# A change to a kernel

A Trainium2 kernel in Tile for eight cores. Each change is traced through the code before it is run; then its result is given, and at the end why.

## The inputs

From the reference program:

~~~python
kernel_name = 'mk_seq_postln_d1_jaxref_r8_4d3ddc'
~~~

The reference program's inputs, by name, type and shape, before any split over the cores:

~~~text
L0_attn_x: bfloat16 [16, 512, 128]
L0_attn_Wq: bfloat16 [128, 128]
L0_attn_Wk: bfloat16 [128, 128]
L0_attn_Wv: bfloat16 [128, 128]
L0_attn_Wo: bfloat16 [128, 128]
L0_attn_bo: bfloat16 [128]
L0_ffn_gamma: bfloat16 [128]
L0_ffn_beta: bfloat16 [128]
L0_ffn_Wg: bfloat16 [8, 128]
L0_ffn_W1: bfloat16 [8, 128, 512]
L0_ffn_b1: bfloat16 [8, 512]
L0_ffn_W2: bfloat16 [8, 512, 128]
L0_ffn_b2: bfloat16 [8, 128]
~~~

## The kernel

This version passes the check below.

~~~python
from contextlib import ExitStack
import ml_dtypes
import numpy as np
import concourse.bass as bass
import concourse.tile as tile
from concourse import mybir
from concourse.libnrt import (
    PhysicalAddress,
    get_dma_mask_from_physical,
    logical_to_physical_core_id,
)
BF = mybir.dt.bfloat16
F32 = mybir.dt.float32
ALU = mybir.AluOpType
ACT = mybir.ActivationFunctionType
AX = mybir.AxisListType
ET = mybir.EngineType
_N_CORES = 8
EPS = 1e-5
NB, S, D = 2, 512, 128
H, HD = 16, 8
E, F = 8, 512
def input_shard_spec():
    return {"L0_attn_x": (("core_a", "core_b", "hbm"), None, None)}
def _const_tables():
    p = np.arange(128)
    ident = np.eye(128, dtype=np.float32)
    maskv = (p[:, None] // 32 == np.arange(32)[None, :] // 8).astype(np.float32)
    tri = (np.arange(32)[None, :] >= p[:, None] % 32).astype(np.float32)
    maskk = np.repeat(((p[:, None] % 32) // 8 == np.arange(4)[None, :]), 32, axis=1).astype(np.float32)
    return np.concatenate([ident, maskk, maskv, tri], axis=1).astype(ml_dtypes.bfloat16)
UNITS = [[0]] + [[i, 16 - i] for i in range(1, 8)] + [[8]]
STEPS = [(kbs, pr) for kbs in UNITS for pr in range(2)]
SCALE = float(1.0 / np.sqrt(8.0))
def kernel(tc: tile.TileContext, ins: dict, outs: list) -> None:
    nc = tc.nc
    cbf_d = nc.inline_tensor(_const_tables(), name="cbf")
    with ExitStack() as ctx:
        _body(tc, nc, ctx, ins, outs[0], cbf_d)
def _body(tc, nc, ctx, ins, out, cbf_d):
    x = ins["L0_attn_x"]
    V, P, A, T = nc.vector, nc.gpsimd, nc.scalar, nc.tensor
    const = ctx.enter_context(tc.sbuf_pool(name="const", bufs=1))
    work = ctx.enter_context(tc.sbuf_pool(name="work", bufs=2))
    ptp = ctx.enter_context(tc.sbuf_pool(name="ptp", bufs=9))
    hp = ctx.enter_context(tc.sbuf_pool(name="hp", bufs=3))
    drp = ctx.enter_context(tc.tile_pool(name="drp", bufs=2, space=bass.MemoryType.DRAM))
    ps_m = ctx.enter_context(tc.psum_pool(name="ps_m", bufs=2))
    actx = ctx.enter_context(ExitStack())
    ps_sc = actx.enter_context(tc.psum_pool(name="ps_sc", bufs=2, reuse_waits="tile"))
    ps_nd = actx.enter_context(tc.psum_pool(name="ps_nd", bufs=1, reuse_waits="tile"))
    ctx.enter_context(tc.manual_schedule())
    x_sb = [const.tile([128, 4, D], BF, name=f"x_sb{b}") for b in range(NB)]
    cbf = const.tile([128, 320], BF, name="cbf_sb")
    wq = const.tile([128, 128], BF, name="wq")
    wk = const.tile([128, 128], BF, name="wk")
    wv = const.tile([128, 128], BF, name="wv")
    wo = const.tile([128, 128], BF, name="wo")
    nc.sync.dma_start(out=x_sb[0][:], in_=x[0].rearrange("(p t) d -> p t d", t=4))
    A.dma_start(out=cbf[:], in_=cbf_d[:])
    nc.sync.dma_start(out=wk[:], in_=ins["L0_attn_Wk"][:])
    A.dma_start(out=wq[:], in_=ins["L0_attn_Wq"][:])
    nc.sync.dma_start(out=wv[:], in_=ins["L0_attn_Wv"][:])
    nc.sync.dma_start(out=x_sb[1][:], in_=x[1].rearrange("(p t) d -> p t d", t=4))
    nc.sync.dma_start(out=wo[:], in_=ins["L0_attn_Wo"][:])
    ident = cbf[:, 0:128]
    maskk = cbf[:, 128:256].rearrange("p (j c) -> p j c", j=4)
    maskv = cbf[:, 256:288]
    tri = cbf[:, 288:320]
    dummy = const.tile([128, 512], BF, name="dummy")
    V.memset(dummy[:], 0.0)
    warm = const.tile([128, 1], F32, name="warm")
    V.memset(warm[:], 0.0)
    A.activation(warm[:], warm[:], ACT.Exp)
    nhalf = const.tile([128, 8], F32, name="nhalf")
    P.memset(nhalf[:], -0.5)
    econst = const.tile([128, 32], F32, name="econst")
    P.memset(econst[:], float(np.e))
    bo_bc = const.tile([128, D], BF, name="bo_bc")
    P.dma_start(out=bo_bc[:], in_=ins["L0_attn_bo"][:].partition_broadcast(128))
    gam = const.tile([128, 1], BF, name="gam")
    bet = const.tile([128, 1], BF, name="bet")
    P.dma_start(out=gam[:], in_=ins["L0_ffn_gamma"][:].rearrange("(d o) -> d o", o=1))
    P.dma_start(out=bet[:], in_=ins["L0_ffn_beta"][:].rearrange("(d o) -> d o", o=1))
    wg = const.tile([8, 128], BF, name="wg")
    P.dma_start(out=wg[:], in_=ins["L0_ffn_Wg"][:])
    b1sb = const.tile([32, 128], BF, name="b1sb")
    P.dma_start(out=b1sb[:], in_=ins["L0_ffn_b1"].rearrange("e (c p) -> (e c) p", p=128))
    b2sb = const.tile([8, 128], BF, name="b2sb")
    P.dma_start(out=b2sb[:], in_=ins["L0_ffn_b2"][:])
    w1 = const.tile([128, E, F], BF, name="w1")
    w2 = const.tile([128, E, 4, D], BF, name="w2")
    for e in range(0, E, 2):
        nc.sync.dma_start(out=w1[:, e:e + 2, :], in_=ins["L0_ffn_W1"][e:e + 2].rearrange("e d f -> d e f"))
        nc.sync.dma_start(out=w2[:, e:e + 2], in_=ins["L0_ffn_W2"][e:e + 2].rearrange("e (c p) d -> p e c d", p=128))
    xb = [const.tile([128, 4, D], F32, name=f"xb{b}") for b in range(NB)]
    qt = [const.tile([128, S], BF, name=f"qt{b}") for b in range(NB)]
    xt = [const.tile([128, S], BF, name=f"xt{b}") for b in range(NB)]
    kbd = [const.tile([128, 16, 4, 32], BF, name=f"kbd{b}") for b in range(NB)]
    vbd = [const.tile([128, 16, 4, 32], BF, name=f"vbd{b}") for b in range(NB)]
    wgt = const.tile([128, 8], BF, name="wgt")
    b1t = const.tile([128, 32], F32, name="b1t")
    gt = [const.tile([128, 4, 8], F32, name=f"gt{b}") for b in range(NB)]
    x2 = [const.tile([128, 4, D], F32, name=f"x2{b}") for b in range(NB)]
    xnt = [const.tile([128, S], BF, name=f"xnt{b}") for b in range(NB)]
    acc = [const.tile([128, 4, D], F32, name=f"acc{b}") for b in range(NB)]
    attnT = [const.tile([128, 16, 32], BF, name=f"attnT{b}") for b in range(NB)]
    mine = [const.tile([128, 4, D], BF, name=f"mine{b}") for b in range(NB)]
    recv = [const.tile([128, _N_CORES, 4, D], BF, name=f"recv{b}") for b in range(NB)]
    def prep_small():
        t = ps_m.tile([128, 512], BF, name="misc")
        T.transpose(t[:, 0:8], wg[:], ident[0:8, 0:8])
        T.transpose(t[:, 8:40], b1sb[:], ident[0:32, 0:32])
        V.tensor_copy(out=wgt[:], in_=t[:, 0:8])
        V.tensor_copy(out=b1t[:], in_=t[:, 8:40])
    def prep_xt(b):
        t = ps_m.tile([128, 4, 128], BF, name="misc")
        for i in range(4):
            T.transpose(t[:, i], x_sb[b][:, i, :], ident)
        V.tensor_copy(out=xt[b][:].rearrange("d (p t) -> d t p", t=4), in_=t[:])
    kt = [const.tile([128, 16, 32], BF, name=f"kt{b}") for b in range(NB)]
    def evac(eng, o, i):
        if eng is A:
            A.copy(out=o, in_=i)
        else:
            eng.tensor_copy(out=o, in_=i)
    def prep_k(b, eng):
        t = ps_m.tile([128, 512], F32, name="misc")
        T.matmul(t[:], wk[:], xt[b][:], start=True, stop=True)
        evac(eng, kt[b][:].rearrange("p k c -> p (k c)"), t[:])
    def prep_kbd(b, k4, eng):
        eng.tensor_tensor(out=kbd[b][:, k4 * 4:k4 * 4 + 4], in0=kt[b][:, k4 * 4:k4 * 4 + 4].unsqueeze(2).to_broadcast([128, 4, 4, 32]),
                          in1=maskk.unsqueeze(1).to_broadcast([128, 4, 4, 32]), op=ALU.mult)
    def prep_q(b, eng):
        t = ps_m.tile([128, 512], F32, name="misc")
        T.matmul(t[:], wq[:], xt[b][:], start=True, stop=True)
        evac(eng, qt[b][:], t[:])
    def prep_v(b, k4):
        t = ps_m.tile([128, 512], F32, name="misc")
        for i in range(4):
            kb = k4 * 4 + i
            for j in range(4):
                T.matmul(t[32 * j:32 * j + 32, i * 128:(i + 1) * 128], xt[b][:, kb * 32:kb * 32 + 32], wv[:],
                         start=True, stop=True, skip_group_check=True)
        V.tensor_tensor(out=vbd[b][:, k4 * 4:k4 * 4 + 4].rearrange("p k g c -> p (k g) c"),
                        in0=t[:].rearrange("p (a c) -> p a c", c=32),
                        in1=maskv.unsqueeze(1).to_broadcast([128, 16, 32]), op=ALU.mult)
    sct, ptt, ndt = {}, {}, {}
    def wid(kbs):
        return sum(512 - 32 * kb for kb in kbs)
    def att_s(b, n, fillw=0):
        kbs, pr = STEPS[n]
        sc = ps_sc.tile([128, 2, 512], F32, name="sc")
        if fillw:
            for gi in range(4):
                T.matmul(sc[32 * gi:32 * gi + 32, 0, 0:fillw], dummy[:, 0:32], dummy[:, 0:fillw], start=True, stop=True, skip_group_check=True)
        c0 = 0
        for kb in kbs:
            w = 512 - 32 * kb
            for gi in range(2):
                g = pr * 2 + gi
                T.matmul(sc[:, gi, c0:c0 + w], kbd[b][32 * g:32 * g + 32, kb].rearrange("p j c -> p (j c)"),
                         qt[b][32 * g:32 * g + 32, 32 * kb:512], start=True, stop=True)
            c0 += w
        pt = ptp.tile([128, 2, 512], BF, name="pt")
        A.activation(pt[:, :, 0:c0], sc[:, :, 0:c0], ACT.Exp, scale=SCALE)
        c0 = 0
        for kb in kbs:
            V.tensor_tensor(out=pt[:, :, c0:c0 + 32], in0=pt[:, :, c0:c0 + 32],
                            in1=tri.unsqueeze(1).to_broadcast([128, 2, 32]), op=ALU.mult)
            c0 += 512 - 32 * kb
        ptt[b, n] = pt
    def att_pv(b, u):
        kbs = UNITS[u]
        pts = [ptt.pop((b, 2 * u + pr)) for pr in range(2)]
        if b not in ndt:
            ndt[b] = [ps_nd.tile([128, S], F32, name=f"nd{i}") for i in range(2)]
        c0 = 0
        for kb in kbs:
            w = 512 - 32 * kb
            for half in range(2):
                for g in range(4):
                    dn = half ^ (g // 2)
                    lhs = maskv if dn else vbd[b][:, kb, g, :]
                    T.matmul(ndt[b][dn][32 * g:32 * g + 32, 32 * kb:512], lhs, pts[g // 2][:, g % 2, c0:c0 + w],
                             start=kb == 0, stop=kb == 8, skip_group_check=True)
            c0 += w
    rect, att_t, scr = {}, {}, {}
    def att_norm(b):
        num, den = ndt[b]
        dt_ = work.tile([128, 16, 4, 8], F32, name="dent")
        rc = work.tile([128, 16, 4], F32, name="rc")
        rec = work.tile([128, S], F32, name="rec")
        at = work.tile([128, 16, 32], BF, name="at")
        scr[b] = drp.tile([128, S], BF, name="scr")
        V.transpose(dt_[:].rearrange("p k j d -> p (k j d)"), den[:])
        yield
        V.reciprocal(rc[:], dt_[:, :, :, 0])
        V.transpose(rec[:].rearrange("p (k j d) -> p k j d", j=4, d=8), rc[:].unsqueeze(3).to_broadcast([128, 16, 4, 8]))
        yield
        V.tensor_tensor(out=at[:].rearrange("p i q -> p q i"), in0=num[:].rearrange("p (q i) -> p q i", i=16),
                        in1=rec[:].rearrange("p (q i) -> p q i", i=16), op=ALU.mult)
        nc.sync.dma_start(out=scr[b][:], in_=at[:].rearrange("p i q -> p (i q)"))
        src = scr[b][:].rearrange("(h d) (q c) -> d q h c", d=8, c=32)
        for i in range(8):
            eng = P if i % 3 == 2 else nc.sync
            eng.dma_start(out=attnT[b][i::8], in_=src[i])
        yield
    mvt = {}
    def ffn_pre(b):
        pj = ps_m.tile([128, 4, D], F32, name="misc")
        av = attnT[b][:].rearrange("p h c -> p (h c)")
        for t in range(4):
            T.matmul(pj[:, t], av[:, t::4], wo[:], start=True, stop=True)
        z = work.tile([128, 4, D], F32, name="z")
        V.tensor_tensor(out=z[:], in0=pj[:], in1=xb[b][:], op=ALU.add)
        yield
        st = work.tile([128, 4, 6], F32, name="st")
        mv = work.tile([128, 4, 2], F32, name="mv")
        for i in range(4):
            V.bn_stats(st[:, i], z[:, i])
        yield
        for i in range(4):
            V.bn_aggr(mv[:, i], st[:, i])
        vv = work.tile([128, 2, 4], F32, name="vv")
        V.tensor_scalar(vv[:, 0], mv[:, :, 1], EPS, None, op0=ALU.add)
        V.tensor_scalar(vv[:, 1], mv[:, :, 1], 1.0 + EPS, EPS * EPS, op0=ALU.mult, op1=ALU.add)
        rr = work.tile([128, 2, 4], F32, name="rr")
        P.tensor_tensor(out=rr[:], in0=vv[:], in1=nhalf[:].rearrange("p (a c) -> p a c", a=2), op=ALU.pow)
        yield
        yield
        yield
        xh = work.tile([128, 4, D], BF, name="xh")
        r1x2 = work.tile([128, 4], F32, name="r1x2")
        for i in range(2):
            V.tensor_scalar(xh[:, i], z[:, i], mv[:, i, 0:1], rr[:, 1, i:i + 1], op0=ALU.subtract, op1=ALU.mult)
        P.tensor_scalar(r1x2[:], rr[:, 0], 2.0, None, op0=ALU.mult)
        yield
        for i in range(2, 4):
            V.tensor_scalar(xh[:, i], z[:, i], mv[:, i, 0:1], rr[:, 1, i:i + 1], op0=ALU.subtract, op1=ALU.mult)
        yield
        t = ps_m.tile([128, 512], BF, name="misc")
        for i in range(4):
            T.transpose(t[:, i * 128:(i + 1) * 128], xh[:, i, :], ident)
        V.tensor_scalar(xnt[b][:], t[:], gam[:], bet[:], op0=ALU.mult, op1=ALU.add)
        yield
        yield
        lg = ps_m.tile([128, 4, 8], F32, name="misc")
        for i in range(4):
            T.matmul(lg[:, i], xnt[b][:, i * 128:(i + 1) * 128], wgt[:], start=True, stop=True)
        lgs = work.tile([128, 4, 8], F32, name="lgs")
        V.tensor_copy(out=lgs[:], in_=lg[:])
        m8 = work.tile([128, 4, 8], F32, name="m8")
        for i in range(4):
            V.max(m8[:, i], lgs[:, i])
        ex = work.tile([128, 4, 8], F32, name="ex")
        V.tensor_tensor(out=ex[:], in0=lgs[:], in1=m8[:, :, 0:1].to_broadcast([128, 4, 8]), op=ALU.subtract)
        P.tensor_tensor(out=ex[:], in0=econst[:].rearrange("p (a c) -> p a c", a=4), in1=ex[:], op=ALU.pow)
        for i in range(4):
            P.tensor_scalar(x2[b][:, i], z[:, i], mv[:, i, 0:1], r1x2[:, i:i + 1], op0=ALU.subtract, op1=ALU.mult)
        msk = work.tile([128, 4, 8], F32, name="msk")
        V.tensor_tensor(out=msk[:], in0=lgs[:], in1=m8[:, :, 1:2].to_broadcast([128, 4, 8]), op=ALU.is_ge)
        yield
        yield
        yield
        yield
        yield
        yield
        zs = work.tile([128, 4], F32, name="zs")
        V.tensor_reduce(zs[:], ex[:], axis=AX.X, op=ALU.add)
        V.tensor_tensor(out=ex[:], in0=ex[:], in1=msk[:], op=ALU.mult)
        ts = work.tile([128, 4], F32, name="ts")
        V.tensor_reduce(ts[:], ex[:], axis=AX.X, op=ALU.add)
        V.scalar_tensor_tensor(ts[:], zs[:], 1e-9, ts[:], op0=ALU.mult, op1=ALU.add)
        V.reciprocal(ts[:], ts[:])
        V.tensor_tensor(out=gt[b][:], in0=ex[:], in1=ts[:].unsqueeze(2).to_broadcast([128, 4, 8]), op=ALU.mult)
        gtb = work.tile([128, 4, 8], BF, name="gtb")
        V.tensor_copy(out=gtb[:], in_=gt[b][:])
        yield
        yield
        t = ps_m.tile([128, 512], BF, name="misc")
        for i in range(4):
            T.transpose(t[0:8, i * 128:(i + 1) * 128], gtb[:, i, :], ident)
        gtt = work.tile([8, S], BF, name="gtt")
        V.tensor_copy(out=gtt[:], in_=t[0:8, :])
        yield
        yield
        t = ps_m.tile([128, 4, D], F32, name="misc")
        for i in range(4):
            T.matmul(t[:, i], gtt[:, i * 128:(i + 1) * 128], b2sb[:], start=True, stop=True)
        V.tensor_tensor(out=acc[b][:], in0=t[:], in1=x2[b][:], op=ALU.add)
        yield
    htt = {}
    def moe_up(b, e, c):
        if c == 0:
            htt[b, e] = hp.tile([128, 4, S], BF, name="ht")
        ht = htt[b, e]
        hps = mpool[0].tile([128, 512], F32, name="hps")
        T.matmul(hps[:], w1[:, e, c * 128:(c + 1) * 128], xnt[b][:], start=True, stop=True)
        A.activation(ht[:, c], hps[:], ACT.Gelu_apprx_tanh, bias=b1t[:, e * 4 + c:e * 4 + c + 1])
    yt = {}
    def moe_down(b, e, i, late=False):
        ht = htt[b, e]
        if i == 0:
            yt[0] = mpool[1].tile([128, 4, D], F32, name="y")
        y = yt[0]
        for c in range(4):
            T.matmul(y[:, i], ht[:, c, i * 128:(i + 1) * 128], w2[:, e, c], start=c == 0, stop=c == 3)
        for k in (range(4) if i == 3 else ()) if not late else (i,):
            V.scalar_tensor_tensor(acc[b][:, k], y[:, k], gt[b][:, k, e:e + 1], acc[b][:, k], op0=ALU.mult, op1=ALU.add)
    def warmup(n, cols):
        for _ in range(n):
            T.matmul(wps[0][:, 0:cols], dummy[:, 0:128], dummy[:, 0:cols], start=True, stop=True, skip_group_check=True)
    def final_ln(b, lo=0, hi=4):
        n = hi - lo
        st = work.tile([128, 4, 6], F32, name="stf")
        mv = work.tile([128, 4, 2], F32, name="mvf")
        for i in range(lo, hi):
            V.bn_stats(st[:, i], acc[b][:, i])
        yield
        for i in range(lo, hi):
            V.bn_aggr(mv[:, i], st[:, i])
        v3 = work.tile([128, 4], F32, name="v3")
        V.tensor_scalar(v3[:, 0:n], mv[:, lo:hi, 1], EPS, None, op0=ALU.add)
        r3 = work.tile([128, 4], F32, name="r3")
        P.tensor_tensor(out=r3[:, 0:n], in0=v3[:, 0:n], in1=nhalf[:, 0:n], op=ALU.pow)
        yield
        yield
        yield
        for i in range(lo, hi):
            V.tensor_scalar(mine[b][:, i], acc[b][:, i], mv[:, i, 0:1], r3[:, i - lo:i - lo + 1], op0=ALU.subtract, op1=ALU.mult)
        yield
    def send(cc, b):
        recv_sem = cc.sems[b]
        for arm in tc.SwitchCoreId(engines=[ET.Pool, ET.SP], n=128):
            rank = arm.logical % 8
            root = logical_to_physical_core_id(arm.logical - rank, arm.node_id_4)
            ra = PhysicalAddress.from_phys(root, node_id=arm.node_id_4)
            if rank != 0:
                mask = get_dma_mask_from_physical(arm.pa.phys, root)
                cc.remote_dma(recv[b][:, rank], mine[b][:], remote_sem=recv_sem, pid=ra.pnc,
                              routing_id=ra.rid, dma_engine_mask=mask)
            else:
                if b == 0:
                    cc.wait_entry_barrier(synchronizes=[recv[0][:], recv[1][:]])
                o = out.rearrange("(r b) (p t) d -> b p r (t d)", b=NB, t=4)[b]
                nc.sync.dma_start(out=o[:, 0], in_=mine[b][:].rearrange("p t d -> p (t d)"))
                total = 0
                for r in range(1, 8):
                    src = logical_to_physical_core_id(arm.logical + r, arm.node_id_4)
                    total += bin(get_dma_mask_from_physical(src, root)).count("1")
                cc.wait_inc(recv_sem, total, acquire=[recv[b][:]])
                nc.sync.dma_start(out=o[:, 1:8], in_=recv[b][:, 1:8].rearrange("p r t d -> p r (t d)"))
    mpool = []
    order = [0, 3, 1, 2]
    def prep1():
        prep_small()
        yield
        prep_xt(1)
        yield
        prep_k(1, V)
        yield
        prep_q(1, V)
        for k4 in order:
            prep_kbd(1, k4, P)
        yield
        for k4 in order:
            prep_v(1, k4)
            yield
    ndt[0] = [ps_nd.tile([128, S], F32, name=f"nd{i}") for i in range(2)]
    wps = [ndt[0][0]]
    warmup(6, 512)
    prep_xt(0)
    warmup(1, 512)
    tk = ps_m.tile([128, 16, 32], F32, name="misc")
    tkf = tk[:].rearrange("p k c -> p (k c)")
    T.matmul(tkf, wk[:], xt[0][:], start=True, stop=True)
    V.tensor_tensor(out=kbd[0][:, 0:4], in0=tk[:, 0:4].unsqueeze(2).to_broadcast([128, 4, 4, 32]),
                    in1=maskk.unsqueeze(1).to_broadcast([128, 4, 4, 32]), op=ALU.mult)
    prep_q(0, A)
    A.copy(out=kt[0][:].rearrange("p k c -> p (k c)"), in_=tkf)
    warmup(2, 512)
    for k4 in order[1:]:
        prep_kbd(0, k4, P)
    for b in range(NB):
        P.tensor_tensor(out=xb[b][:], in0=x_sb[b][:], in1=bo_bc[:].unsqueeze(1).to_broadcast([128, 4, D]), op=ALU.add)
    jobs = []
    def tick():
        if jobs:
            try:
                next(jobs[0])
            except StopIteration:
                jobs.pop(0)
                tick()
    def idle(n):
        for _ in range(n):
            yield
    seq = [(b, n) for b in range(NB) for n in range(18)]
    pv = []
    for b, n in seq:
        att_s(b, n)
        if b == 0 and n < 4:
            prep_v(0, order[n])
        if n % 2 == 1:
            pv.append((b, n // 2))
        if (b, n) == (0, 5):
            jobs.append(prep1())
        if n % 2 == 1 and len(pv) > 1 and not (b, n) == (1, 3):
            att_pv(*pv.pop(0))
        if (b, n) == (1, 5):
            att_pv(*pv.pop(0))
        if (b, n) == (1, 1):
            jobs += [att_norm(0), idle(6), ffn_pre(0)]
        tick()
    while pv:
        att_pv(*pv.pop(0))
    for _ in att_norm(1):
        pass
    actx.close()
    mpool.append(ctx.enter_context(tc.psum_pool(name="ps_h", bufs=4, reuse_waits="tile")))
    mpool.append(ctx.enter_context(tc.psum_pool(name="ps_y", bufs=2, reuse_waits="tile")))
    ups = [(b, e, c) for b in range(NB) for e in range(E) for c in range(4)]
    for _ in range(6):
        moe_up(*ups.pop(0))
        tick()
    while jobs:
        tick()
    jobs += [idle(10), ffn_pre(1)]
    def moe(k):
        b, e, i = k // 32, (k // 4) % 8, k % 4
        if ups:
            moe_up(*ups.pop(0))
        moe_down(b, e, i, late=k >= 60)
        if k == 32:
            jobs.append(final_ln(0))
        tick()
    for k in range(56):
        moe(k)
    with tc.collective(replica_groups=[list(range(8))], shared_outs=[recv[0][:], recv[1][:]], sems=2) as cc:
        send(cc, 0)
        for k in range(56, 64):
            moe(k)
        for _ in final_ln(1):
            pass
        send(cc, 1)
~~~

## The check

Each version is built for the chip and then run in the instruction-level simulator with its race detector on. The run must end, and the outputs must be finite and agree with the reference within bounds. A version can fail by a data race, a semaphore race, a deadlock, NaN or inf, wrong values, a read of memory that it has not written, or a refusal by the build. The simulator fills memory that was never written with NaN and refuses most reads of bytes that still belong to an earlier tile. Tile gives a tile its slot at its first write; tiles of one tag take their slots in the order in which the code first writes them, while other ready work may be reordered; a deadlock over slots is found when the kernel is built.

## Change 1, to the kernel above

~~~diff
--- before.py
+++ after.py
@@ -164,12 +164,15 @@
             c0 += w
         pt = ptp.tile([128, 2, 512], BF, name="pt")
         A.activation(pt[:, :, 0:c0], sc[:, :, 0:c0], ACT.Exp, scale=SCALE)
+        ptt[b, n] = pt
+    def att_tri(b, n):
+        kbs, pr = STEPS[n]
+        pt = ptt[b, n]
         c0 = 0
         for kb in kbs:
             V.tensor_tensor(out=pt[:, :, c0:c0 + 32], in0=pt[:, :, c0:c0 + 32],
                             in1=tri.unsqueeze(1).to_broadcast([128, 2, 32]), op=ALU.mult)
             c0 += 512 - 32 * kb
-        ptt[b, n] = pt
     def att_pv(b, u):
         kbs = UNITS[u]
         pts = [ptt.pop((b, 2 * u + pr)) for pr in range(2)]
@@ -206,7 +209,7 @@
             eng = P if i % 3 == 2 else nc.sync
             eng.dma_start(out=attnT[b][i::8], in_=src[i])
         yield
-    mvt = {}
+    xdone = set()
     def ffn_pre(b):
         pj = ps_m.tile([128, 4, D], F32, name="misc")
         av = attnT[b][:].rearrange("p h c -> p (h c)")
@@ -243,6 +246,7 @@
         for i in range(4):
             T.transpose(t[:, i * 128:(i + 1) * 128], xh[:, i, :], ident)
         V.tensor_scalar(xnt[b][:], t[:], gam[:], bet[:], op0=ALU.mult, op1=ALU.add)
+        xdone.add(b)
         yield
         yield
         lg = ps_m.tile([128, 4, 8], F32, name="misc")
@@ -396,26 +400,30 @@
         for _ in range(n):
             yield
     seq = [(b, n) for b in range(NB) for n in range(18)]
-    pv = []
-    for b, n in seq:
-        att_s(b, n)
-        if b == 0 and n < 4:
-            prep_v(0, order[n])
-        if n % 2 == 1:
-            pv.append((b, n // 2))
-        if (b, n) == (0, 5):
+    vat = {0: 0, 1: 3, 4: 1, 6: 2}
+    for idx, (b, n) in enumerate(seq):
+        att_s(b, n, fillw=320 if n % 2 == 0 and idx else 0)
+        if b == 0 and n in vat:
+            prep_v(0, vat[n])
+        if (b, n) == (0, 7):
             jobs.append(prep1())
-        if n % 2 == 1 and len(pv) > 1 and not (b, n) == (1, 3):
-            att_pv(*pv.pop(0))
-        if (b, n) == (1, 5):
-            att_pv(*pv.pop(0))
+        tick()
+        if idx:
+            att_tri(*seq[idx - 1])
+        if n % 2 == 1 and idx > 1:
+            pb, pn = seq[idx - 2]
+            if (b, n) != (1, 3):
+                att_pv(pb, pn // 2)
         if (b, n) == (1, 1):
             jobs += [att_norm(0), idle(6), ffn_pre(0)]
-        tick()
-    while pv:
-        att_pv(*pv.pop(0))
+        if (b, n) == (1, 4):
+            att_pv(1, 0)
+    att_tri(*seq[-1])
+    att_pv(1, 8)
     for _ in att_norm(1):
         pass
+    while 0 not in xdone:
+        tick()
     actx.close()
     mpool.append(ctx.enter_context(tc.psum_pool(name="ps_h", bufs=4, reuse_waits="tile")))
     mpool.append(ctx.enter_context(tc.psum_pool(name="ps_y", bufs=2, reuse_waits="tile")))
@@ -423,7 +431,7 @@
     for _ in range(6):
         moe_up(*ups.pop(0))
         tick()
-    while jobs:
+    while len(jobs) > 0:
         tick()
     jobs += [idle(10), ffn_pre(1)]
     def moe(k):
~~~

### Trace

1. Hunks in order.
 - `att_s` / `att_tri`: the triangular mask on `pt` (pool `ptp`, 9 slots) moves to its own function, and `ptt[b, n]` is set before it.
 - `mvt` becomes `xdone`, and `xdone.add(b)` follows the write of `xnt[b]`.
 - Main loop: `fillw=320` on even steps after the first (writes `sc` bank 0). `prep_v(0, ...)` moves to n = 0, 1, 4, 6. `prep1` starts at (0,7). `tick()` comes before the mask and `att_pv`. The `pv` list is replaced by `seq[idx - 2]`, with `att_pv(1, 0)` at (1,4).
 - Tail: last mask, `att_pv(1, 8)`, and `while 0 not in xdone: tick()`.
 - `while jobs` becomes `while len(jobs) > 0`, which is the same test.

2. Names. `mvt` is used nowhere else in the printed kernel, and neither is `pv` outside the replaced loop. `xdone` is bound in `_body` before any generator runs. `ptt[b, n]` is set in `att_s(b, n)` and read by `att_tri` one iteration later, so the key must not be popped in between. At odd idx the pops are idx-3 and idx-2, while the mask handles idx-1. The key is present.

3. Is every `pt` masked before `att_pv` reads it? The mask for step m is emitted at idx = m+1.
 - idx 3 (0,3): `att_tri` on step 2, then `att_pv(0, 0)` pops steps 0 and 1, masked at idx 1 and 2.
 - idx 11: unit 4 pops steps 8 and 9, masked at 9 and 10.
 - idx 19 (1,1): `seq[17]` is (0,17), unit 8, steps 16 and 17, masked at 17 and 18.
 - idx 21 (1,3): skipped.
 - idx 22 (1,4): `att_pv(1, 0)` pops steps 18 and 19, masked at 19 and 20.
 - idx 23 (1,5): unit 1, steps 20 and 21, masked at 21 and 22.
 - idx 35 (1,17): unit 7.
 - After the loop, `att_tri(*seq[-1])` masks step 35, then `att_pv(1, 8)` pops 34 and 35.

 Every unit 0 to 8 occurs once per batch, kb 0 first (`start`) and kb 8 last (`stop`). Nothing is read unmasked.

4. Is `vbd[0]` written before each use? `vat` gives k4 = 0 at n=0 (kb 0-3), 3 at n=1 (kb 12-15), 1 at n=4 (kb 4-7) and 2 at n=6 (kb 8-11). Unit 0 runs at n=3, unit 1 (1,15) at n=5, unit 2 (2,14) at n=7 and unit 3 (3,13) at n=9, all on k4 0 and 3. Unit 4 (4,12) runs at n=11 and needs k4 1, done at n=4. Unit 5 (5,11) runs at n=13 and needs k4 2, done at n=6. Units 6, 7 and 8 come later. No early read.

5. Does the late `prep1` finish before batch 1? The job is appended at (0,7) and ticked in the same iteration. n=7 runs prep_small, 8 prep_xt(1), 9 prep_k, 10 prep_q and the four prep_kbd on Pool, 11 to 14 the four prep_v. n=15 ends it. `att_s(1, 0)` at idx 18 reads `qt[1]` and `kbd[1]`, both emitted at n=10. `x_sb[1]`, `wg` and `b1sb` are loaded in the prelude. Closed.

6. The single-slot `nd0`/`nd1` tiles: does `att_pv(1, 0)` write the new tile before the last read of batch 0's is emitted? That would give a slot cycle if that read in turn waited for the write or for work behind it on TensorE. `att_norm(0)` is appended at (1,1) after that tick. At (1,2) it reads `den`, at (1,3) it builds `rec`, and at (1,4) it multiplies with `num`. In iteration (1,4), `tick()` precedes `if (b, n) == (1, 4): att_pv(1, 0)`. The final read is emitted first by one position in the same iteration, so TensorE waits on a VectorE instruction that waits only on earlier work. No cycle.

7. `ptp` slots. Step m needs the slot of step m-9. Its latest pop is m'+4 (step 18 at idx 22), below m'+9. Nine slots suffice. `sc` has 2 slots; step m waits for the Exp of m-2, emitted earlier.

8. The fill. `T.matmul(sc[32 * gi:32 * gi + 32, 0, 0:fillw], dummy[:, 0:32], dummy[:, 0:fillw], ...)` has K=128, M=32, N=320, within 512 columns. `dummy` is memset by VectorE in the prelude. Can it corrupt scores? The real matmul has `start=True`, and the Trainium skill (PSUM) says such a matmul clears the bits of the bank over the quadrants it writes, then overwrites. Two-kb units total 512 columns, e.g. [1,15]: 480+32. Unit 0 has 512, so all fill columns are overwritten. Unit 8 has w=256, leaving zeros in 256:320, but Exp reads `0:c0` = 0:256. No fill value reaches `pt`.

9. Can the fill and the scores collide in PSUM as TensorE writes from different row tiles into one bank? The skill warns of that pair. The fill uses all 128 rows from row 0. It occurs only for even n, so pr=0, and bank 0 (gi=0) gets g=0, rows 0:32, also starting at row 0. Both occupy row group 0, so the two are not in disjoint row tiles, and the skill says matmuls on TensorE start and complete in program order. gi=1 with rows 32:64 goes to bank 1, which the fill never touches. The four fills are column tiles on disjoint partitions, which may share a bank. The slot's previous Exp must release it before the fill, the tile's first write. A detector stricter about mixed tile shapes is the only residue.

10. `xnt[0]` before `moe_up`. `att_norm(0)` has three yields ((1,2) to (1,4)). (1,5) pops it and takes idle 1; (1,10) takes idle 6; (1,11) starts `ffn_pre(0)` with `pj` and `z`. Then (1,12) bn_stats, (1,13) aggr and pow, (1,14) and (1,15) empty, (1,16) and (1,17) the `xh` halves. The transposes and `xnt[0]` now fall after the loop, one tick later than before. `while 0 not in xdone` issues exactly that tick before `moe_up` reads `xnt[0]`. The loop ends, as the job is at the head of `jobs`. The remaining segments run in the six ticks and the `while len(jobs) > 0` loop, so `gt[0]` and `acc[0]` precede `moe_down`.

11. `misc` tiles (2 slots): each is written and last read inside one segment, with no yield between, so interleaving `tick` elsewhere cannot hold a slot. `work` tags: `att_norm(1)` runs amid `ffn_pre(0)`, but their tags differ, and each tag has at most two tiles at that point. `actx.close()` follows the last `nd` and `sc` use.

12. The in-place mask on VectorE waits for ScalarE's Exp and precedes the TensorE read; all are Tile-tracked accesses of `pt`. Emission order keeps every dependency backward, so no cycle arises from the deferral.

13. Weighing: no fault found. The riskiest new access is the fill into `sc` bank 0 next to the 32-row score matmul, closed by `start=True` and the shared row start at g=0. The tightest ordering is `att_pv(1, 0)` at (1,4), closed by `tick()` preceding it. The forecast is that the version passes.

Verdict before the run: it passes the check (chance of passing: 88 in 100).

### Result

The version passed the check.

## Why change 1 passed

A near version read memory that it had not written, or went out of bounds:

~~~text
concourse.bass_interp.WorkerFailure: Worker process crashed during simulation: 1 (exit code 1), 2 (exit code 1), 3 (exit code 1), 4 (exit code 1), 5 (exit code 1), 6 (exit code 1), 7 (exit code 1), 8 (exit code 1)
Worker 1 raised RuntimeError: Attempt to read data for sbuf tensor xnt0_180 (id: 41) accessed memory that's uninitialized
(The other workers' errors are in this exception's `raised`, and on stderr.)
~~~

From that version to this one:

~~~diff
--- before.py
+++ after.py
@@ -210,5 +210,5 @@
             eng.dma_start(out=attnT[b][i::8], in_=src[i])
         yield
-    mvt = {}
+    xdone = set()
     def ffn_pre(b):
         pj = ps_m.tile([128, 4, D], F32, name="misc")
@@ -247,4 +247,5 @@
             T.transpose(t[:, i * 128:(i + 1) * 128], xh[:, i, :], ident)
         V.tensor_scalar(xnt[b][:], t[:], gam[:], bet[:], op0=ALU.mult, op1=ALU.add)
+        xdone.add(b)
         yield
         yield
@@ -422,4 +423,6 @@
     for _ in att_norm(1):
         pass
+    while 0 not in xdone:
+        tick()
     actx.close()
     mpool.append(ctx.enter_context(tc.psum_pool(name="ps_h", bufs=4, reuse_waits="tile")))
@@ -429,5 +432,5 @@
         moe_up(*ups.pop(0))
         tick()
-    while jobs:
+    while len(jobs) > 0:
         tick()
     jobs += [idle(10), ffn_pre(1)]
~~~

The weak point is the one-tick shift of `ffn_pre(0)`. `att_norm(0)` is now appended after the iteration's `tick()`, so it starts at (1,2). Three ticks go to it, (1,2) to (1,4), and six to `idle(6)`, (1,5) to (1,10). `ffn_pre(0)` takes (1,11) to (1,17), which ends with the second half of `xh`. The next segment, with the transposes and the write `V.tensor_scalar(xnt[b][:], ...)`, has not been issued when the loop ends. In the old order, `tick()` came last, so it was issued at (1,17).

`moe_up` reads `xnt[b][:]` as its moving operand, and the first `moe_up(*ups.pop(0))` precedes its own `tick()`. The line `while 0 not in xdone: tick()` issues the missing segment first, and `xdone.add(b)` stands directly after the write.

The near version differs only by the `xdone` lines and the loop test. `while len(jobs) > 0` tests the same as `while jobs`, so the guard is what matters. Its message names `xnt0_180` as uninitialized. It does not name the reader, but the code leaves one: only the first `moe_up` is issued before that write, since the `tick()` right after it issues the missing segment.

The rule comes from the code and the message: Tile orders a read after writes already issued, so a read issued before its only write sees unwritten memory.

The trace in hindsight. The forecast was right. Step 10 decided it: it counts the ticks, finds the `xnt[0]` write one tick past the loop, and closes it with `while 0 not in xdone`. The pass settles, in the simulator, step 9's residue about a detector "stricter about mixed tile shapes", and, when the kernel is built, step 6's slot order for `nd0` and `nd1`. It settles nothing about the chip. Step 13 names the fill as the riskiest access and `att_pv(1, 0)` as the tightest ordering, while the near version's run shows that the order of `xnt[0]` and `moe_up`, without the guard, was the place that had already failed; step 10 still covered it.

To carry over. When a `tick()` moves ahead of the line that appends jobs, recount the ticks up to the first consumer outside the loop; if the producing segment falls past the loop's end, check that a guard issues it before that read.
